# A change to a kernel

A Trainium2 kernel in raw Bass. Each change is traced through the code before it is run; then its result is given, and at the end why.

## The inputs

From the reference program:

~~~python
kernel_name = 'mk_conv_attn_hybrid_d2_conv_nhwc768_r4_42ea50'
~~~

The reference program's inputs, by name, type and shape:

~~~text
x: float32 [8, 16, 16, 192]
L0_conv_n1_w: float32 [192]
L0_conv_n1_b: float32 [192]
L0_conv_qkv_w: float32 [192, 576]
L0_conv_qkv_b: float32 [576]
L0_conv_proj_w: float32 [192, 192]
L0_conv_proj_b: float32 [192]
L0_conv_rel_pos_h: float32 [27, 16]
L0_conv_rel_pos_w: float32 [27, 16]
L0_conv_n2_w: float32 [192]
L0_conv_n2_b: float32 [192]
L0_conv_lin1_w: float32 [192, 768]
L0_conv_lin1_b: float32 [768]
L0_conv_lin2_w: float32 [768, 192]
L0_conv_lin2_b: float32 [192]
L1_attn_W_qkv: float32 [192, 576]
L1_attn_b_qkv: float32 [576]
L1_attn_W_out: float32 [192, 192]
L1_attn_b_out: float32 [192]
L1_ffn_phi: float32 [4, 256, 192]
L1_ffn_w1: float32 [4, 192, 768]
L1_ffn_b1: float32 [4, 768]
L1_ffn_w2: float32 [4, 768, 192]
L1_ffn_b2: float32 [4, 192]
~~~

## The kernel

This version passes the check below. Parts that the changes do not touch are left out, as marked.

~~~python
from contextlib import ExitStack
import concourse.bass as bass
from concourse import mybir
P = 128
F32 = mybir.dt.float32
F32R = mybir.dt.float32r
BF16 = mybir.dt.bfloat16
ALU = mybir.AluOpType
ACT = mybir.ActivationFunctionType
AX = mybir.AxisListType
B, H, W, D = 8, 16, 16, 192
T = H * W
TT = T // P
PAIRS = B // 2
NT = 2 * TT
N = NT * P
R1 = D - P
MLP = 4 * D
MC = MLP // P
WS, NH, HD = 14, 12, 16
G, HG = 3, 4
HP = NH // 2
HALF = WS // 2
QT = HALF * WS
QR = HALF * W
EW = W - WS
EREAL = 2 * H * EW
EPAD = WS * WS - EW * EW
EKEYS = EREAL + EPAD
UH = 2
MAIN = 2 * NH // UH
UNITS = MAIN + NH // UH
OUTS = UNITS // 2
V_BANKS = 7, 6, 5
REL_BANKS = (2, 4, 5, 1), (7, 3, 6, 0)
AH, AD = 3, 64
NE, NS = 4, 256
ST = NE * NS // P
CQ, CK, CV = 0, G * P, 2 * G * P
CL1 = CV + D
CA = CL1 + MLP
CAV = CA + 3 * P
CPHI = CA + 3 * D
CW1 = CPHI + NE * NS
WALL = CW1 + NE * MLP
CHUNK = 256
N1, CQB, CKB, N2, L1B = (2 * G + n for n in (0, 4, 6, 8, 12))
E1B = L1B + MC
NCHUNK = WALL // CHUNK
QKV_CHUNKS = -(-CL1 // CHUNK)
QKV = QKV_CHUNKS * CHUNK
A_CHUNKS = CW1 // CHUNK
L2ROW = 96
VB = 7 * HD
EPS = 1e-5
NEG = -1.0e30
def build(nc, x, xe, wall0, wall1, rel, wp, w2a, w2e, bias_cols, bias_rows, b2r, c_ident, c_keys,
          c_border, c_mask, out):
    with ExitStack() as ctx:
        def sb(name, shape, dt=F32):
            return ctx.enter_context(nc.sbuf_tensor(name, shape, dt))
        def sem(name):
            return ctx.enter_context(nc.semaphore(name))
        xres = sb("xres", [P, B * TT, D])
        ws = sb("ws", [P, 4, CW1], F32R)
        with nc.sbuf_tensor("room", [P, 4 * (WALL - CW1)], F32) as room:
            pass
        wx = sb("wx", [P, 4, WALL - CW1], F32R)
        xs = sb("xs", [P, 3, N + P + 4 * QT], F32R)
        ident = sb("ident", [P, P])
# ... lines 71 to 83 left out
        AREA = 16640
        area = sb("area", [P, AREA])
        ps = ctx.enter_context(nc.psum_tensor("ps", [P, 8, 512], F32))
        def views(spec):
            got, at = [], 0
            for shape in spec:
                size = 1
                for n in shape:
                    size *= n
                v = area[:, at:at + size]
                if len(shape) == 2:
                    v = v.rearrange("p (a b) -> p a b", b=shape[1])
                elif len(shape) == 3:
                    v = v.rearrange("p (a b c) -> p a b c", b=shape[1], c=shape[2])
                elif len(shape) == 4:
                    v = v.rearrange("p (a b c d) -> p a b c d", b=shape[1], c=shape[2], d=shape[3])
                got.append(v)
                at += size
            assert at <= AREA, at
            return got
        (qs, qb, ka, kae, pp, pt, xedge) = views([
            (2 * HP, T), (2 * HP, EREAL), (HP, 2, T), (HP, 2, EKEYS), (3, 2 * UH, EKEYS), (2, 2, 512), (D,)])
        ve = room[:, 0:NT * HP * VB].rearrange("p (t a c) -> p t a c", a=HP, c=VB)
        vee = room[:, NT * HP * VB:(NT + 3) * HP * VB].rearrange("p (t a c) -> p t a c", a=HP, c=VB)
        den = room[:, (NT + 3) * HP * VB:(NT + 3) * HP * VB + 2 * N].rearrange("p (u n) -> p u n", u=2)
        at = (NT + 3) * HP * VB + 2 * N
        relt = room[:, at:at + 2 * W * P].rearrange("p (a b) -> p a b", b=P)
        at += 2 * W * P
        pt2 = room[:, at:at + 4 * 512].rearrange("p (a b c) -> p a b c", a=2, b=2)
        pts = pt[:, 0], pt[:, 1], pt2[:, 0], pt2[:, 1]
        first = pp.rearrange("p a b c -> p (a b c)")[:, 0:2 * QKV].rearrange("p (k c) -> p k c", k=2)
        kc, kec = pt[:, 0, 1, 0:T], pt[:, 1, 0, 0:EKEYS]
        qraw = pp.rearrange("p a b c -> p (a b c)")[:, 0:G * N].rearrange("p (g n) -> p g n", g=G)
        (hT, w2l) = views([(MC, N), (MC, D)])
        CAT = MC * N + MC * D
        (_, cqk, cq2, cv, _, cp, cpt, co) = views([
            (CAT,), (2, 2, N), (2, 2, N), (2 * NT, AH, AD + 1), (376,), (2, 3 * P), (2, 3 * P), (NT, D)])
        CU = 2 * AH
        CUNITS = PAIRS * CU
        (dd, dt_, _, ct, bc, w2x, b2row) = views([
            (2, 2, NE * NS), (4, 2, T), (ST * 2,), (ST, N), (N,), (NE * MC, D), (NE, D)])
        yy = area[:, 0:2 * ST * (D + 1)].rearrange("p (b s d) -> p b s d", b=2, d=D + 1)
        hTd = area[:, 2 * ST * (D + 1):2 * ST * (D + 1) + MC * N].rearrange("p (a b) -> p a b", b=N)
        slots = [ws[:, k, 0:NE * 2 * NS] for k in range(3)]
        dstat = sb("dstat", [P, 5, 2 * ST])
        ncm, csum, rcs = (dstat[:, k, :] for k in range(3))
        pm = dstat[:, 3:5, :].rearrange("p a b -> p (a b)").rearrange("p (n s) -> p n s", s=ST)
        nrm, rrs = sb("nrm", [P, NT]), sb("rrs", [P, NT])
        identb = sb("identb", [P, P], BF16)
        maskb = sb("maskb", [P, P], BF16)
        ot0, ot1 = area[:, AREA - 2 * N:AREA - N], area[:, AREA - N:AREA]
        ld_x, ld_w, ld_c, ld_l2, ld_w2, ld_p, ld_e, ld_q, ld_r = (
            sem(n) for n in ("ld_x", "ld_w", "ld_c", "ld_l2", "ld_w2", "ld_p", "ld_e", "ld_q", "ld_r"))
        setup_dve, setup_pool, setup_act, dve_own, pool_own = (
            sem(n) for n in ("setup_dve", "setup_pool", "setup_act", "dve_own", "pool_own"))
        w_split, q_hi, q_lo = (
            sem(n) for n in ("w_split", "q_hi", "q_lo"))
        ln_mv, ln_rstd, ln_xn, ln_tr, ln_tr_e, ln_xt, ln_xt_e, ln_hi, ln_split = (
            sem(n) for n in ("ln_mv", "ln_rstd", "ln_xn", "ln_tr", "ln_tr_e", "ln_xt", "ln_xt_e", "ln_hi", "ln_split"))
        a_q, a_k, a_v, a_qraw, a_ka, a_kb, a_ve, a_kae, a_rel, a_qa = (
            sem(n) for n in ("a_q", "a_k", "a_v", "a_qraw", "a_ka", "a_kb", "a_ve", "a_kae", "a_rel", "a_qa"))
        a_qw, a_qb, a_xw, a_hi = (
            sem(n) for n in ("a_qw", "a_qb", "a_xw", "a_hi"))
        a_s, a_nm, a_p, a_t, a_pta, a_o, a_own, a_on = (
            sem(n) for n in ("a_s", "a_nm", "a_p", "a_t", "a_pta", "a_o", "a_own", "a_on"))
        o_tr, o_td, o_ta, o_proj, o_res = (
            sem(n) for n in ("o_tr", "o_td", "o_ta", "o_proj", "o_res"))
        b_h, b_gelu, b_y, b_res = (
            sem(n) for n in ("b_h", "b_gelu", "b_y", "b_res"))
        c_qk, c_v, c_qt, c_ve, c_s, c_nm, c_p, c_t, c_pt, c_o = (
            sem(n) for n in ("c_qk", "c_v", "c_qt", "c_ve", "c_s", "c_nm", "c_p", "c_t", "c_pt", "c_o"))
        c_own, c_on = (
            sem(n) for n in ("c_own", "c_on"))
        d_l, d_ra, d_rv, d_rt, d_pm, d_nm, d_bt, d_bc, d_cs, d_ce = (
            sem(n) for n in ("d_l", "d_ra", "d_rv", "d_rt", "d_pm", "d_nm", "d_bt", "d_bc", "d_cs", "d_ce"))
        d_ncm, d_dt, d_rc, d_own, d_dn, d_dtr, d_de, d_da = (
            sem(n) for n in ("d_ncm", "d_dt", "d_rc", "d_own", "d_dn", "d_dtr", "d_de", "d_da"))
        d_st, d_sh, d_ss, d_h, d_gelu, d_y, d_ye, d_o, d_res, stored = (
            sem(n) for n in ("d_st", "d_sh", "d_ss", "d_h", "d_gelu", "d_y", "d_ye", "d_o", "d_res", "stored"))
        mm = nc.tensor.matmul
        def product(out_, wcols, xcols, weights_moving=False):
            x0, x1, x2 = xcols
            c0, c1 = wcols
            w_ = ws[:, :, c0:c1] if c0 < CW1 else wx[:, :, c0 - CW1:c1 - CW1]
            pairs = [(w_[:, 0], x0), (w_[:, 1], x0), (w_[:, 0], x1), (w_[:, 2], x2), (w_[:, 3], x2)]
            for n, (wp_, xp_) in enumerate(pairs):
                l, r = (xp_, wp_) if weights_moving else (wp_, xp_)
                last = mm(out_, l, r, start=n == 0, stop=n == len(pairs) - 1)
            return last
        def xcols(a, b):
            return [xs[:, k, a:b] for k in range(3)]
        def scols(a, b):
            return [s[:, a:b] for s in slots]
        def loop(eng, body):
            with eng.Fori(0, PAIRS - 1) as it:
                body(it, True)
            body(PAIRS - 1, False)
        def unit(u):
            if u < MAIN:
                return QR, 2, 2 * QT, u // HP, u % HP
            return P, 1, EKEYS, None, u - MAIN
        def operands(a):
            return a % 2 * G + a // 2
        from_one = dict(pe=(a_v, a_s, b_y, d_st, d_o, d_y, o_proj), dve=(o_res, b_res, a_on, d_res, d_ye, d_ss),
                        act=(b_gelu, d_gelu, a_pta))
        def start_counts(eng, name):
            for s_ in from_one[name]:
                eng.sem_inc(s_, 1)
        def slot_cols(t, b, h):
            return t.rearrange("p (e b s) -> p e b s", e=NE, b=2)[:, 2 * h:2 * h + 2, b, :]
        gate = [sem(f"gate_{n}") for n in ("pe", "dve", "pool")]
        def gated(eng, n):
            eng.sem_inc(gate[n], 1)
        def position_terms(copy, cols, q):
            got = ps[:, REL_BANKS[cols][q], 0:384]
            got = got.rearrange("p (a y k) -> p a y k", k=4, a=2 * G) if cols else \
                got.rearrange("p (k a x) -> p a k x", k=4, a=2 * G)
            for r in range(HG):
                rows = slice(64 * (r % 2) + 32 * cols, 64 * (r % 2) + 32 * cols + 32)
                to = qs[rows, r // 2 * 2 * G:(r // 2 + 1) * 2 * G].rearrange("p a (y x) -> p a y x", x=W)
                to = to[:, :, :, 4 * q:4 * q + 4] if cols else to[:, :, 4 * q:4 * q + 4, :]
                last = copy(to, got[32 * r:32 * r + 32])
            return last
        block = ctx.enter_context(nc.Block())
        @block.sync
        def _(sp):
            sp.dma_start(xres[:, 0:NT, :], x[0:N].rearrange("(t p) d -> p t d", p=P)).then_inc(ld_x, 16)
            sp.dma_start(xedge, xe[0]).then_inc(ld_x, 16)
            for k, wall in enumerate((wall0, wall1)):
                sp.dma_start(first[:, k], wall[:, 0:QKV]).then_inc(ld_q, 16)
            for dst, src in ((ident[:], c_ident), (bcol[:], bias_cols), (brow[:], bias_rows), (kc, c_keys),
# ... lines 215 to 217 left out
            for r in range(HG):
                q = slice(32 * r, 32 * r + 32)
                sp.dma_start(relt[q, :, q], rel[q]).then_inc(ld_p, 16)
            sp.dma_start(xres[:, NT:, :], x[N:].rearrange("(t p) d -> p t d", p=P)).then_inc(ld_r, 16)
# ... lines 222 to 230 left out
            for it in range(PAIRS):
                sp.wait_ge(d_res, 1 + NT * (it + 1))
                sp.dma_start(out[it * N:(it + 1) * N].rearrange("(t p) d -> p t d", p=P),
                             xres[:, it * NT:(it + 1) * NT, :]).then_inc(stored, 16)
            sp.wait_ge(stored, 16 * PAIRS)
        @block.gpsimd
        def _(pool):
            nc.gpsimd.memset(mhalf[:], -0.5).then_inc(setup_pool, 1)
            pool.wait_ge(setup_pool, 1)
            nc.gpsimd.memset(ot1[R1:P, :], 1.0).then_inc(setup_pool, 1)
            pool.wait_ge(setup_pool, 2)
            nc.gpsimd.memset(relt.rearrange("p a b -> p (a b)"), 0.0).then_inc(setup_pool, 1)
            pool.wait_ge(setup_pool, 3)
            def norm_scale(f, tiles, k):
                pool.wait_ge(ln_mv, f + 1)
                gated(pool, 2)
                nc.gpsimd.tensor_scalar(rstd[:, 0:tiles], mv[:, 0:tiles, 1], EPS, 1.0, ALU.add, ALU.mult)\
                    .then_inc(pool_own, 1)
                pool.wait_ge(pool_own, k)
                nc.gpsimd.tensor_tensor(rstd[:, 0:tiles], rstd[:, 0:tiles], mhalf[:, 0:tiles], ALU.pow)\
                    .then_inc(ln_rstd, 1)
            def split_chunk(c, k, experts=False, final=False):
                pool.wait_ge(ld_w, (c - QKV_CHUNKS) * 32 + 32)
                gated(pool, 2)
                to, cols = ws, bass.ds(c * CHUNK, CHUNK)
                if experts:
                    to, cols = wx, bass.ds(c * CHUNK - CW1, CHUNK)
                nc.gpsimd.tensor_copy(to[:, 0, cols], stage[:, 0, :]).then_inc(pool_own, 1)
                nc.gpsimd.tensor_copy(to[:, 2, cols], stage[:, 1, :]).then_inc(pool_own, 1)
# ... lines 260 to 313 left out
            def dispatch_combine(n):
                for s in range(ST):
                    pool.wait_ge(d_rc, n * ST + s + 1)
                    nc.gpsimd.tensor_tensor(dt_[:, s % 4], dt_[:, s % 4],
                                            rcs[:, 2 * s:2 * s + 2].unsqueeze(2).broadcast_to([P, 2, T]), ALU.mult)\
                        .then_inc(d_dn, 1)
                pool.wait_ge(d_bc, n + 1)
                for s in range(ST):
                    nc.gpsimd.tensor_tensor(ct[:, s, :], ct[:, s, :], bc, ALU.add).then_inc(d_cs, 1)
# ... lines 323 to 337 left out
        def _(dve):
            V = nc.vector
            start_counts(dve, "dve")
            def tiles_of(n, tiles):
                return [xres[:, n * NT + j, :] for j in range(NT)] + ([xedge] if tiles > NT else [])
            def front_norm(f, n, tiles, used=()):
                front_stats(f, n, tiles)
                front_scale(f, n, tiles, range(tiles), used)
            def front_stats(f, n, tiles):
                xt_ = tiles_of(n, tiles)
                if tiles > NT:
                    dve.wait_ge(ld_e, 16 * n)
                for j in range(tiles):
                    last = V.bn_stats(st6[:, j, :], xt_[j])
                last.then_inc(dve_own, 1)
                dve.wait_ge(dve_own, f + 1)
                gated(dve, 1)
                for j in range(tiles):
                    last = V.bn_aggr(mv[:, j, :], st6[:, j, :])
                last.then_inc(ln_mv, 1)
# ... lines 358 to 386 left out
            def residual(it, banks, ready, n0, done):
                for b in range(2):
                    dve.wait_ge(ready, 2 * n0 + b + 2)
                    rows = xres[:, bass.ds(it * NT + 2 * b, 2), :]
                    V.tensor_tensor(rows, ps[:, banks[b], 0:2 * D].rearrange("p (t d) -> p t d", d=D), rows,
                                    ALU.add).then_inc(done, 1)
            def heads(v_):
                return v_.rearrange("p a (b c) -> p a b c", c=HD)[:, :, 0:5:4, :]
# ... lines 395 to 438 left out
            def body_a(it, nxt):
# ... lines 440 to 462 left out
                def sums(d):
                    dve.wait_ge(a_o, it * OUTS + d + 1)
                    n = 2 * QR if 2 * d < MAIN else P
                    V.reciprocal(den[:, d % 2, 0:n], ps[:, 6 + d % 2, 0:n]).then_inc(a_own, 1)
# ... lines 467 to 485 left out
                for u in range(UNITS + 6):
                    if u < UNITS:
# ... lines 488 to 492 left out
                        V.tensor_reduce(nm[0:rows, u % 2, 0:UH * parts],
                                        ps[0:rows, b0:b0 + UH, 0:parts * keys].rearrange("p h (t k) -> p h t k", k=keys),
                                        AX.X, ALU.max, negate=True).then_inc(a_nm, 1)
                    if u >= 6 and u % 2 == 0:
                        sums((u - 6) // 2)
# ... lines 498 to 512 left out
            def body_b(it, nxt):
                front_norm(it + (PAIRS + 1), it + 1 if nxt else 0, NT)
                front_split(it + (PAIRS + 1), NT, (b_h, MC * it + MC))
                residual(it, (4, 5), b_y, it, b_res)
# ... lines 517 to 519 left out
            def front_low(f, used):
                for s_, v_ in used:
                    dve.wait_ge(s_, v_)
                dve.wait_ge(ln_xt, 2 * f + 1)
                V.tensor_tensor(xs[:, 1, 0:N], ps[:, 7, :], xs[:, 0, 0:N].bitcast(F32), ALU.subtract).then_inc(ln_hi, 1)
                dve.wait_ge(ln_xt, 2 * f + 2)
                V.tensor_tensor(xs[R1:P, 2, 0:N], ps[R1:P, 6, :], xs[R1:P, 2, 0:N].bitcast(F32), ALU.subtract)\
                    .then_inc(ln_split, 1)
            def values_out(j, b, bank):
                dve.wait_ge(c_v, 2 * j + b + 1)
                for t in range(2):
                    last = V.tensor_tensor(cv[:, j % 2 * NT + 2 * b + t, :, 0:AD],
                                           ps[:, bank, t * D:t * D + D].rearrange("p (h c) -> p h c", c=AD),
                                           brow[:, 1, :].rearrange("p (h c) -> p h c", c=AD), ALU.add)
                last.then_inc(c_ve, 1)
            def maxima(w):
                dve.wait_ge(c_s, w + 1)
                if w >= 4:
                    dve.wait_ge(c_p, w - 3)
                V.reduce_max(cnm[:, w % 4, 0:1], ps[:, w % 3, 0:P], AX.X, negate=True)
                V.reduce_max(cnm[:, w % 4, 1:2], ps[:, w % 3, P:3 * P], AX.X, negate=True).then_inc(c_nm, 1)
            def normal(w):
                it, u = divmod(w, CU)
                b, h = divmod(u, AH)
                dve.wait_ge(c_o, w + 1)
                if it and h == 0:
                    dve.wait_ge(o_tr, 2 * it + b - 1)
                po = ps[:, 5, 0:2 * (AD + 1)].rearrange("p (t c) -> p t c", c=AD + 1)
                V.reciprocal(rs[:, w % 2, 0:2], po[:, :, AD]).then_inc(c_own, 1)
                dve.wait_ge(c_own, w + 1)
                V.tensor_tensor(co[:, 2 * b:2 * b + 2, AD * h:AD * h + AD], po[:, :, 0:AD],
                                rs[:, w % 2, 0:2].unsqueeze(2).broadcast_to([P, 2, AD]), ALU.mult).then_inc(c_on, 1)
            def image_residual(it, b):
                dve.wait_ge(o_proj, 2 * (PAIRS + it) + b + 2)
                rows = xres[:, it * NT + 2 * b:it * NT + 2 * b + 2, :]
                V.tensor_tensor(rows, ps[:, 7, 0:2 * D].rearrange("p (t d) -> p t d", d=D), rows, ALU.add)\
                    .then_inc(o_res, 1)
            def front_of(j):
                return 2 * PAIRS + j, j % PAIRS, NT
# ... lines 559 to 584 left out
            def body_d(it, nxt):
                for s in range(ST + 5):
                    if s < ST:
# ... lines 588 to 591 left out
                        V.tensor_reduce(ncm[:, 2 * s:2 * s + 2], ct[:, s, :].rearrange("p (b t) -> p b t", b=2),
                                        AX.X, ALU.max, negate=True).then_inc(d_ncm, 1)
                    if 2 <= s < ST + 2:
                        v = s - 2
# ... lines 596 to 598 left out
                        V.tensor_reduce(pm[:, :, v], ps[:, 4 + v % 2, :].rearrange("p (n c) -> p n c", c=P),
                                        AX.X, ALU.max).then_inc(d_pm, 1)
                    if s == ST + 1:
                        dve.wait_ge(d_pm, it * ST + ST)
                        V.tensor_reduce(nrm[:], pm, AX.X, ALU.max, negate=True).then_inc(d_nm, 1)
                    if s >= 5 and s % 2 == 0:
                        dve.wait_ge(d_dtr, it * ST + s - 4)
# ... lines 606 to 609 left out
                for h in range(2):
                    for b in range(2):
                        dve.wait_ge(d_sh, it * 4 + 2 * h + b + 1)
                        bank = 4 * h + 2 * b
                        V.tensor_tensor(slot_cols(slots[1], b, h), ps[:, bank, :].rearrange("p (e s) -> p e s", e=2),
                                        slot_cols(slots[0], b, h).bitcast(F32), ALU.subtract)
                        V.tensor_tensor(slot_cols(slots[2], b, h)[R1:P],
                                        ps[R1:P, bank + 1, :].rearrange("p (e s) -> p e s", e=2),
                                        slot_cols(slots[2], b, h)[R1:P].bitcast(F32), ALU.subtract).then_inc(d_ss, 1)
                if nxt:
                    front_norm(it + (3 * PAIRS + 1), it + 1, NT, [(d_st, 1 + 4 * it + 4)])
                for e in range(NE):
                    for b in range(2):
                        dve.wait_ge(d_y, 1 + it * 2 * NE + 2 * e + b + 1)
                        if e + b == 0:
                            V.memset(yy[:, :, :, D:D + 1], 1.0)
                        V.tensor_tensor(yy[:, b, 2 * e:2 * e + 2, 0:D],
                                        ps[:, 4 + b, 0:2 * D].rearrange("p (s d) -> p s d", d=D),
                                        b2row[:, e, :].unsqueeze(1).broadcast_to([P, 2, D]), ALU.add).then_inc(d_ye, 1)
                    if nxt and e == 3:
                        front_split(it + (3 * PAIRS + 1), NT, (d_l, ST * it + ST))
                for k in range(2):
                    dve.wait_ge(d_o, 1 + it * 2 + k + 1)
                    po = ps[:, 6 + k, 0:2 * (D + 1)].rearrange("p (t c) -> p t c", c=D + 1)
                    V.reciprocal(rrs[:, 2 * k:2 * k + 2], po[:, :, D]).then_inc(d_own, 1)
                    dve.wait_ge(d_own, it * 2 + k + 1)
                    for t in range(2):
                        xt_ = xres[:, it * NT + 2 * k + t, :]
                        V.scalar_tensor_tensor(xt_, po[:, t, 0:D], rrs[:, 2 * k + t:2 * k + t + 1], xt_,
                                               ALU.mult, ALU.add).then_inc(d_res, 1)
            loop(dve, body_d)
        @block.scalar
        def _(act):
            A = nc.scalar
            start_counts(act, "act")
            def front_turned(f, tiles, affine):
                for k in range(3 if tiles > NT else 2):
                    front_turned_part(f, affine, k)
            def front_turned_part(f, affine, k):
                def norm(k):
                    if not affine:
                        return {}
                    return dict(scale=bcol[:, affine + k:affine + k + 1], bias=bcol[:, affine + 2 + k:affine + 3 + k])
                if k == 0:
                    act.wait_ge(ln_split, f)
                if k < 2:
                    act.wait_ge(ln_tr, 2 * f + k + 1)
                    A.activation(xt[:, k, 0:N], ps[:, 7, :], ACT.Identity, **norm(k)).then_inc(ln_xt, 1)
                else:
                    act.wait_ge(ln_tr_e, f + 1)
                    for k in range(2):
                        last = A.activation(xt[:, k, N:N + P], ps[:, 7, k * P:k * P + P], ACT.Identity, **norm(k))
                    last.then_inc(ln_xt_e, 1)
# ... lines 663 to 681 left out
            def body_a(it, nxt):
# ... lines 683 to 696 left out
                for u in range(UNITS + 2):
                    if u >= 2:
# ... lines 699 to 702 left out
                        if v >= 4:
                            act.wait_ge(a_o, it * OUTS + v // 2 - 1)
                        A.activation(pts[v % 4][0:half, :, 0:wide], ps[0:half, 4:6, 0:wide], ACT.Copy)\
                            .then_inc(a_pta, 1)
                    if u < UNITS:
# ... lines 708 to 711 left out
                        for k in range(UH * parts):
                            c0 = k % parts * keys
                            last = A.activation(pp[0:rows, u % 3, k, 0:keys],
                                                ps[0:rows, UH * (u % 2) + k // parts, c0:c0 + keys],
                                                ACT.Exp, bias=nm[0:rows, u % 2, k:k + 1])
                        last.then_inc(a_p, 1)
# ... lines 718 to 721 left out
            def body_b(it, nxt):
                act.wait_ge(b_y, 1 + it * 2)
                for m in range(MC):
                    act.wait_ge(b_h, it * MC + m + 1)
                    A.activation(hT[:, m, :], ps[:, m % 4, :], ACT.Gelu, bias=bcol[:, L1B + m:L1B + m + 1])\
                        .then_inc(b_gelu, 1)
                front_turned(it + (PAIRS + 1), NT, N2 if nxt else 0)
            loop(act, body_b)
            def keys_out(j, k, bank):
                act.wait_ge(c_qk, 3 * j + k + 1)
                if j >= 2:
                    act.wait_ge(c_s, CU * (j - 1))
                if k == 0:
                    A.activation(cqk[:, j % 2, 0, :], ps[:, bank, :], ACT.Identity, scale=AD ** -0.5,
                                 bias=bcol[:, CQB:CQB + 1]).then_inc(c_qt, 1)
                elif k == 1:
                    A.activation(cqk[:, j % 2, 1, :], ps[:, bank, :], ACT.Identity, bias=bcol[:, CKB:CKB + 1])\
                        .then_inc(c_qt, 1)
                else:
                    A.activation(cq2[0:AD, j % 2, 0, :], ps[0:AD, bank, :], ACT.Identity, scale=AD ** -0.5,
                                 bias=bcol[0:AD, CQB + 1:CQB + 2])
                    A.activation(cq2[0:AD, j % 2, 1, :], ps[AD:P, bank, :], ACT.Identity, bias=bcol[AD:P, CKB + 1:CKB + 2])\
                        .then_inc(c_qt, 1)
            def exponentials(w):
                act.wait_ge(c_nm, w + 1)
                if w >= 2:
                    act.wait_ge(c_t, w - 1)
                A.activation(cp[:, w % 2, 0:P], ps[:, w % 3, 0:P], ACT.Exp, bias=cnm[:, w % 4, 0:1])
                A.activation(cp[:, w % 2, P:3 * P], ps[:, w % 3, P:3 * P], ACT.Exp, bias=cnm[:, w % 4, 1:2])\
                    .then_inc(c_p, 1)
            def turned_out(w):
                act.wait_ge(c_t, w + 1)
                if w >= 2:
                    act.wait_ge(c_o, w - 1)
                A.activation(cpt[:, w % 2, :], ps[:, 3 + w % 2, 0:3 * P], ACT.Copy).then_inc(c_pt, 1)
            def front_high(f, k, last_v):
                if k == 0:
                    act.wait_ge(c_v, last_v)
                act.wait_ge(ln_tr, 2 * f + k + 1)
                A.activation(xs[:, 2 * k, 0:N], ps[:, 7 - k, :], ACT.Copy).then_inc(ln_xt, 1)
            def image_out(it, b):
                act.wait_ge(o_tr, 2 * it + b + 1)
                if it:
                    act.wait_ge(o_proj, 2 * (PAIRS + it - 1) + b + 2)
                A.activation(ot0[:, T * b:T * b + T], ps[:, 7, 0:T], ACT.Copy)
                A.activation(ot1[0:R1, T * b:T * b + T], ps[0:R1, 7, T:2 * T], ACT.Copy).then_inc(o_ta, 1)
            for k in range(3):
                keys_out(0, k, (6, 7, 2)[k])
# ... lines 770 to 773 left out
                if w + 1 < CUNITS:
                    exponentials(w + 1)
                if turn:
                    front_high(2 * PAIRS + it + 1, 0, 2 * it + 2)
                if more and u in (2, 3):
                    keys_out(it + 1, 2 * u - 4, 6)
                turned_out(w)
                if turn:
                    front_high(2 * PAIRS + it + 1, 1, 2 * it + 2)
                if more and u == 2:
                    keys_out(it + 1, 1, 7)
                if u == 1 and it:
                    image_out(it - 1, 1)
                if u == 4:
                    image_out(it, 0)
            image_out(PAIRS - 1, 1)
            def body_d(it, nxt):
                for s in range(ST + 4):
                    if s < ST and s % 2 == 0:
                        act.wait_ge(d_l, it * ST + s + 1)
                        A.activation(ct[:, s, :], ps[:, s % 4, :], ACT.Copy).then_inc(d_ra, 1)
                    if 1 <= s <= ST:
                        v = s - 1
                        act.wait_ge(d_ncm, it * ST + v + 1)
                        if v >= 4:
                            act.wait_ge(d_dtr, it * ST + v - 3)
                        for b in range(2):
                            last = A.activation(dt_[:, v % 4, b, :], ct[:, v, b * T:b * T + T], ACT.Exp,
                                                bias=ncm[:, 2 * v + b:2 * v + b + 1],
                                                accum_out=csum[:, 2 * v + b:2 * v + b + 1])
                        last.then_inc(d_dt, 1)
                    if s >= 5 and s % 2:
                        act.wait_ge(d_dtr, it * ST + s - 4)
                        A.activation(dd[:, :, :, (s - 5) * P:(s - 4) * P],
                                     ps[:, 6, :].rearrange("p (b j c) -> p b j c", b=2, c=P), ACT.Copy)\
                            .then_inc(d_da, 1)
                for h in range(2):
                    for b in range(2):
                        act.wait_ge(d_st, 1 + it * 4 + 2 * h + b + 1)
                        bank = 4 * h + 2 * b
                        A.activation(slot_cols(slots[0], b, h), ps[:, bank, :].rearrange("p (e s) -> p e s", e=2), ACT.Copy)
                        A.activation(slot_cols(slots[2], b, h), ps[:, bank + 1, :].rearrange("p (e s) -> p e s", e=2),
                                     ACT.Copy).then_inc(d_sh, 1)
                for e in range(NE):
                    if nxt and e in (1, 2):
                        front_turned_part(it + (3 * PAIRS + 1), 0, e - 1)
                    act.wait_ge(d_y, 1 + it * 2 * NE + 2 * e)
                    for m in range(MC):
                        act.wait_ge(d_h, it * NE * MC + e * MC + m + 1)
                        A.activation(hTd[:, m, :], ps[:, (e * MC + m) % 4, :], ACT.Gelu_apprx_tanh,
                                     bias=bcol[:, E1B + e * MC + m:E1B + e * MC + m + 1]).then_inc(d_gelu, 1)
                for s in range(ST):
                    act.wait_ge(d_cs, it * ST + s + 1)
                    A.activation(ct[:, s, :], ct[:, s, :], ACT.Exp).then_inc(d_ce, 1)
            loop(act, body_d)
        @block.tensor
        def _(pe):
            tr = nc.tensor.transpose
            start_counts(pe, "pe")
            def front_turn(f, tiles):
                for k in range(3 if tiles > NT else 2):
                    front_turn_part(f, k)
            def front_turn_part(f, k, *free):
                if k == 0:
                    pe.wait_ge(ln_xn, f + 1)
                    for s_, v_ in free:
                        pe.wait_ge(s_, v_)
                pe.wait_ge(ln_xt, 2 * f + k)
                if k < 2:
                    for j in range(NT):
                        last = tr(ps[:, 7, j * P:j * P + P], xn[:, j, k * P:k * P + P], ident[:])
                    last.then_inc(ln_tr, 1)
                else:
                    for k in range(2):
                        last = tr(ps[:, 7, k * P:k * P + P], xn[:, NT, k * P:k * P + P], ident[:])
                    last.then_inc(ln_tr_e, 1)
            pe.wait_ge(ld_c, 16 * 6)
            front_turn(0, NT + 1)
            pe.wait_ge(ld_p, 16 * HG)
            pe.wait_ge(q_hi, 1)
            pe.wait_ge(q_lo, 1)
            def scores_full(u, i, h):
                for t in range(2):
                    for k in range(UH):
                        q = slice(64 * k, 64 * k + 64)
                        keys = ka[q, operands(h), i, :].rearrange("p (y x) -> p y x", x=W)[:, 0:WS, 0:WS]
                        last = mm(ps[0:QR, UH * (u % 2) + k, 2 * QT * t:2 * QT * t + 2 * QT],
                                  qs[q, 2 * operands(h) + i, QR * t:QR * t + QR], keys, start=True, stop=True)
                return last
            def scores_border(u, h):
                for i in range(2):
                    for k in range(UH):
                        q = slice(64 * k, 64 * k + 64)
                        last = mm(ps[64 * i:64 * i + 64, UH * (u % 2) + k, 0:EKEYS],
                                  qb[q, 2 * operands(h) + i, :], kae[q, operands(h), i, :], start=True, stop=True)
                return last
            def values(d, n):
                rows, parts, keys, i, h = unit(2 * d)
                at, vc = n * parts * rows, slice(n * 3 * HD, n * 3 * HD + 4 * HD)
                for k in range(2) if parts == 2 else ((2, 0, 1), (0, 1, 2))[n]:
                    for p in range(2):
                        o, turned = ps[64 * p:64 * p + 64, 6 + d % 2, :], pts[(2 * d + p) % 4]
                        if parts == 2:
                            last = mm(o[:, 0:2 * QR], ve[0:QT, 2 * i + k, h + p, vc], turned[0:QT, k, at:at + 2 * QR],
                                      start=n + k == 0, stop=n + k == 2)
                        elif k == 2:
                            last = mm(o[:, 0:P], vee[:, 2, h + p, vc], turned[:, 1, at:at + P], start=n == 0, stop=n == 1)
                        else:
                            part = slice(64 * k, 64 * k + 64)
                            last = mm(o[:, part], vee[:, k, h + p, vc], turned[:, 0, at + 64 * k:at + 64 * k + 64],
                                      start=False, stop=False)
                return last
            def queries(g):
                product(ps[:, g, :], (CQ + g * P, CQ + g * P + P), xcols(0, N)).then_inc(a_q, 1)
            def keys_of(g):
                product(ps[:, 3 + g, :], (CK + g * P, CK + g * P + P), xcols(0, N)).then_inc(a_k, 1)
            def body_a(it, nxt):
                pe.wait_ge(o_res, 1 + it * 2)
                pe.wait_ge(a_qraw, it * G + 3)
                gated(pe, 0)
                q4 = qraw.rearrange("p g (i t) -> p (g i) t", i=2)
                for step in range(4):
# ... lines 896 to 900 left out
                    if step:
                        gated(pe, 0)
                    for k in range(4):
                        at = 4 * step + k
                        for cols in range(2):
                            rows = q4.rearrange("p a (y x) -> p a y x", x=W)
                            to = ps[:, REL_BANKS[cols][step], 0:384]
                            to = to.rearrange("p (a y k) -> p k a y", k=4, a=2 * G)[:, k] if cols else \
                                to[:, 96 * k:96 * k + 96]
                            last = mm(to, relt[:, W * cols + at, :],
                                      rows[:, :, :, at] if cols else rows[:, :, at, :], start=True, stop=True)
                    last.then_inc(a_rel, 1)
                pe.wait_ge(a_xw, it * 3 + 3)
                for i in range(2):
                    pe.wait_ge(a_qw, it * 4 + 1 + 2 * i)
                    gated(pe, 0)
                    for t in range(2):
                        at = N + P + (2 * i + t) * QT
                        last = product(ps[0:QT, V_BANKS[i], t * D:t * D + D], (CV, CV + D), xcols(at, at + QT), True)
                    last.then_inc(a_v, 1)
                pe.wait_ge(a_qa, it * 4 + 3)
                gated(pe, 0)
                product(ps[:, V_BANKS[2], 0:D], (CV, CV + D), xcols(N, N + P), True).then_inc(a_v, 1)
                base = it * UNITS
                for u in range(UNITS + 4):
# ... lines 926 to 981 left out
            def project(which, banks):
                for j in range(NT):
                    dst = ps[:, banks[j // 2], (j % 2) * D:(j % 2) * D + D]
                    mm(dst, ot0[:, j * P:j * P + P], wproj[:, which, 0, :], start=True, stop=False)
                    last = mm(dst, ot1[0:R1 + 1, j * P:j * P + P], wproj[0:R1 + 1, which, 1, :], start=False, stop=True)
                    if j % 2:
                        last.then_inc(o_proj, 1)
# ... lines 989 to 1000 left out
            def body_b(it, nxt):
                pe.wait_ge(ln_split, it + (PAIRS + 1))
                for m in range(MC):
                    pe.wait_ge(b_gelu, 1 + it * MC + max(0, m - 3))
                    product(ps[:, m % 4, :], (CL1 + m * P, CL1 + m * P + P), xcols(0, N)).then_inc(b_h, 1)
                front_turn_part(it + (PAIRS + 1), 0)
                pe.wait_ge(ld_l2, 16)
# ... lines 1008 to 1020 left out
            loop(pe, body_b)
            def keys(j, k, bank):
                product(ps[:, bank, :], (CA + k * P, CA + k * P + P), xcols(0, N)).then_inc(c_qk, 1)
            def image_values(b, bank):
                for t in range(2):
                    at = (2 * b + t) * P
                    last = product(ps[:, bank, t * D:t * D + D], (CAV, CAV + D), xcols(at, at + P), True)
                last.then_inc(c_v, 1)
            def scores(w):
# ... lines 1030 to 1044 left out
                mm(bank[:, P:3 * P], q[:, t0 + P:t0 + T], k[:, t0:t0 + T], start=True, stop=False)
                mm(bank[:, 2 * P:3 * P], identb[:], maskb[:], start=False, stop=True).then_inc(c_s, 1)
            def turning(w):
                if w < 2:
                    pe.wait_ge(c_ve, w + 1)
                else:
                    pe.wait_ge(c_pt, w - 1)
                pe.wait_ge(c_p, w + 1)
                for k in range(3):
                    last = tr(ps[:, 3 + w % 2, k * P:k * P + P], cp[:, w % 2, k * P:k * P + P], ident[:])
                last.then_inc(c_t, 1)
# ... lines 1056 to 1068 left out
            def image_turn(it, b):
                pe.wait_ge(c_on, CU * it + AH * b + AH)
                for t in range(2):
                    tr(ps[:, 7, t * P:t * P + P], co[:, 2 * b + t, 0:P], ident[:])
                for t in range(2):
                    last = tr(ps[0:R1, 7, T + t * P:T + t * P + P], co[:, 2 * b + t, P:D], ident[:])
                last.then_inc(o_tr, 1)
            def image_project(it, b):
                pe.wait_ge(o_ta, 2 * it + b + 1)
                for j in (2 * b, 2 * b + 1):
                    dst = ps[:, 7, (j % 2) * D:(j % 2) * D + D]
                    mm(dst, ot0[:, j * P:j * P + P], wproj[:, 1, 0, :], start=True, stop=False)
                    last = mm(dst, ot1[0:R1 + 1, j * P:j * P + P], wproj[0:R1 + 1, 1, 1, :], start=False, stop=True)
                last.then_inc(o_proj, 1)
            def next_turn(f, k):
                for n in range(NT):
                    last = tr(ps[:, 7 - k, n * P:n * P + P], xn[:, n, k * P:k * P + P], ident[:])
                last.then_inc(ln_tr, 1)
# ... lines 1087 to 1149 left out
            def body_d(it, nxt):
                pe.wait_ge(ln_split, it + (3 * PAIRS + 1))
                def to_slots(b, h):
                    for part in range(2):
                        for j in range(2):
                            last = mm(ps[:, 4 * h + 2 * b + part, :], xn[:, 2 * b + j, part * P:part * P + P],
                                      dd[:, b, j, 512 * h:512 * h + 512], start=j == 0, stop=j == 1)
                    last.then_inc(d_st, 1)
                for s in range(ST + 4):
                    if s < ST:
                        if s >= 4:
                            pe.wait_ge(d_rv if s % 2 else d_ra, it * 4 + s // 2 - 1)
                        product(ps[:, s % 4, :], (CPHI + s * P, CPHI + s * P + P), xcols(0, N)).then_inc(d_l, 1)
                    if 1 <= s <= ST:
                        v = s - 1
                        pe.wait_ge(d_rv if v % 2 else d_ra, it * 4 + v // 2 + 1)
                        if v >= 2:
                            pe.wait_ge(d_pm, it * ST + v - 1)
                        for n in range(NT):
                            last = tr(ps[:, 4 + v % 2, n * P:n * P + P], ct[:, v, n * P:n * P + P], ident[:])
                        last.then_inc(d_rt, 1)
                    if s >= 4:
                        v = s - 4
                        if v == 0:
                            pe.wait_ge(o_res, 1 + 4 * PAIRS)
                            pe.wait_ge(d_res, 1 + it * NT)
                        pe.wait_ge(d_dn, it * ST + v + 1)
                        if v >= 2:
                            pe.wait_ge(d_de if v % 2 else d_da, it * 4 + v // 2)
                        for n in range(NT):
                            last = tr(ps[:, 6 + v % 2, n * P:n * P + P],
                                      dt_[:, v % 4, n // 2, n % 2 * P:n % 2 * P + P], ident[:])
                        last.then_inc(d_dtr, 1)
                    if s in (ST, ST + 1):
                        if s == ST:
                            pe.wait_ge(d_de, it * 4 + 2)
                            pe.wait_ge(d_da, it * 4 + 2)
                            gated(pe, 0)
                        to_slots(s - ST, 0)
                pe.wait_ge(d_nm, it + 1)
                for n in range(NT):
                    last = tr(ps[:, 4, n * P:n * P + P], nrm[:, n:n + 1].broadcast_to([P, P]), ident[:])
                last.then_inc(d_bt, 1)
                pe.wait_ge(d_bc, it + 1)
                pe.wait_ge(d_de, it * 4 + 4)
                pe.wait_ge(d_da, it * 4 + 4)
                gated(pe, 0)
                for b in range(2):
                    to_slots(b, 1)
                pe.wait_ge(ld_w2, 32)
                pe.wait_ge(w_split, NCHUNK - QKV_CHUNKS)
                pe.wait_ge(d_ss, 1 + it * 4 + 2)
                for e in range(NE):
                    for m in range(MC):
                        if e == 0 and m == 2:
                            pe.wait_ge(d_ss, 1 + it * 4 + 4)
                        pe.wait_ge(d_gelu, 1 + it * NE * MC + max(0, e * MC + m - 3))
                        product(ps[:, (e * MC + m) % 4, :], (CW1 + (e * MC + m) * P, CW1 + (e * MC + m) * P + P),
                                scols(512 * e, 512 * e + 512)).then_inc(d_h, 1)
                    pe.wait_ge(d_gelu, 1 + it * NE * MC + e * MC + MC - 1)
                    pe.wait_ge(d_ye, 1 + it * 2 * NE + 2 * e)
                    for b in range(2):
                        for s in range(2):
                            for m in range(MC):
                                if b + s == 0 and m == MC - 1:
                                    pe.wait_ge(d_gelu, 1 + it * NE * MC + e * MC + MC)
                                last = mm(ps[:, 4 + b, s * D:s * D + D], hTd[:, m, b * T + s * P:b * T + s * P + P],
                                          w2x[:, e * MC + m, :], start=m == 0, stop=m == MC - 1)
                        last.then_inc(d_y, 1)
                    if nxt and e < 2:
                        front_turn_part(it + (3 * PAIRS + 1), e)
                pe.wait_ge(d_ye, 1 + it * 2 * NE + 2 * NE - 2)
                for n in range(NT):
                    for s in range(ST):
                        if n == 0:
                            pe.wait_ge(d_ce, it * ST + s + 1)
                        if n == 0 and s == ST - 2:
                            pe.wait_ge(d_ye, 1 + it * 2 * NE + 2 * NE)
                        last = mm(ps[:, 6 + n // 2, (n % 2) * (D + 1):(n % 2 + 1) * (D + 1)], ct[:, s, n * P:n * P + P],
                                  yy[:, n // 2, s, :], start=s == 0, stop=s == ST - 1)
                    if n % 2:
                        last.then_inc(d_o, 1)
            loop(pe, body_d)
INPUTS = ("x", "xe", "wall0", "wall1", "rel", "wp", "w2a", "w2e", "bias_cols", "bias_rows", "b2r", "c_ident", "c_keys",
          "c_border", "c_mask")
def lay_out(v):
    import numpy as np
    f = np.float32
    v = {k.replace("L0_conv_", "c_").replace("L1_attn_", "a_").replace("L1_ffn_", "f_"): np.asarray(a)
         for k, a in v.items()}
    x = v["x"]
    border = np.concatenate([x[:, :, WS:W].reshape(B, -1, D), x[:, WS:H].reshape(B, -1, D)], 1)
    def spread(w):
        out = np.zeros((w.shape[0], G, HG, 32), f)
        out[..., 0:HD] = w.reshape(-1, G, HG, HD)
        return out.reshape(w.shape[0], G * P)
    qkv, aq = v["c_qkv_w"], v["a_W_qkv"]
    wall = np.concatenate([
        spread(qkv[:, 0:D]), spread(qkv[:, D:2 * D]), qkv[:, 2 * D:], v["c_lin1_w"],
        aq[:, 0:P], aq[:, D:D + P], aq[:, P:D], aq[:, D + P:2 * D], aq[:, 2 * D:],
        v["f_phi"].reshape(NE * NS, D).T, v["f_w1"].transpose(1, 0, 2).reshape(D, NE * MLP)], 1)
    rel = np.zeros((HG, 32, 2, W, 32), f)
    for c in range(HD):
        rel[:, c, 0, :, c] = 1
    for y in range(W):
        for k in range(WS):
            rel[:, 0:HD, 0, y, HD + k] = v["c_rel_pos_h"][y % WS - k + WS - 1]
            rel[:, 0:HD, 1, y, HD + k] = v["c_rel_pos_w"][y % WS - k + WS - 1]
        rel[:, HD, :, y, 30 + (y >= WS)] = 1
    wp = np.zeros((P, 2, 2, D), f)
    for n, (w, b) in enumerate(((v["c_proj_w"], v["c_proj_b"]), (v["a_W_out"], v["a_b_out"]))):
        wp[:, n, 0], wp[0:R1, n, 1], wp[R1, n, 1] = w[0:P], w[P:], b
    wp[L2ROW, 0, 1] = v["c_lin2_b"]
    cols = np.zeros((P, 48), f)
# ... lines 1264 to 1266 left out
    cols[:, G:2 * G] = spread(cb[None, D:2 * D]).reshape(G, P).T
    for at, w, b in ((N1, v["c_n1_w"], v["c_n1_b"]), (N2, v["c_n2_w"], v["c_n2_b"])):
        cols[:, at], cols[:, at + 1] = w[0:P], np.concatenate([w[P:], w[P:]])
        cols[:, at + 2], cols[:, at + 3] = b[0:P], np.concatenate([b[P:], b[P:]])
    cols[:, CQB], cols[0:AD, CQB + 1] = ab[0:P], ab[P:D]
    cols[:, CKB], cols[AD:P, CKB + 1] = ab[D:D + P], ab[D + P:2 * D]
    cols[:, L1B:L1B + MC] = v["c_lin1_b"].reshape(MC, P).T
    cols[:, E1B:E1B + NE * MC] = v["f_b1"].reshape(NE * MC, P).T
    rows = np.concatenate([cb[None, 2 * D:], ab[None, 2 * D:], v["f_b2"]])
    def key(y, xx, y0=0, y1=0, x0=0, x1=0):
        got = np.zeros((2, 64), f)
        got[:, HD + y % WS] = got[:, 32 + HD + xx % WS] = 1
        got[:, 30], got[:, 31], got[:, 62], got[:, 63] = y0 * NEG, y1 * NEG, x0 * NEG, x1 * NEG
        return got.reshape(P)
    def real(y, xx):
        if y < WS and xx < WS:
            return key(y, xx)
        return key(y, xx, y0=y >= WS, y1=y < WS, x0=xx >= WS, x1=xx < WS)
# ... lines 1285 to 1290 left out
    got = dict(
        x=x.reshape(B * T, D), xe=border.reshape(PAIRS, P, D), wall0=wall[0:P],
        wall1=np.concatenate([wall[P:], wall[P:]]),
        rel=rel.reshape(P, 2 * W, 32), wp=wp, w2a=v["c_lin2_w"].reshape(MC, P, D).transpose(1, 0, 2),
        w2e=v["f_w2"].reshape(NE * MC, P, D).transpose(1, 0, 2), bias_cols=cols,
        bias_rows=np.broadcast_to(rows[None, 0:2], (P, 2, D)), b2r=np.broadcast_to(rows[None, 2:], (P, NE, D)),
        c_ident=np.eye(P, dtype=f),
        c_keys=ckeys, c_border=cborder, c_mask=mask)
    return {k: np.ascontiguousarray(a) for k, a in got.items()}
def kernel(**inputs):
    import concourse.bacc as bacc
    from concourse.bass_utils import run_bass_kernel_spmd
    laid = lay_out(inputs)
    nc = bacc.Bacc("TRN2", target_bir_lowering=False, num_devices=1)
    args = {k: nc.dram_tensor("in_" + k, laid[k].shape, F32, kind="ExternalInput").ap() for k in INPUTS}
    out = nc.dram_tensor("out", (B * T, D), F32, kind="ExternalOutput").ap()
    build(nc, **args, out=out)
    r = run_bass_kernel_spmd(nc, [{"in_" + k: laid[k] for k in INPUTS}], core_ids=[0])
    return r.results[0]["out"].reshape(B, H, W, D)
~~~

## The check

Each version is built for the chip and then run in the instruction-level simulator with its race detector on. The run must end, and the outputs must be finite and agree with the reference within bounds. A version can fail by a data race, a semaphore race, a deadlock, NaN or inf, wrong values, a read of memory that it has not written, or a refusal by the build. The simulator fills memory that was never written with NaN and refuses most reads of bytes that still belong to an earlier tile.

## Change 1, to the kernel above

~~~diff
--- before.py
+++ after.py
@@ -125,6 +125,7 @@
         yy = area[:, 0:2 * ST * (D + 1)].rearrange("p (b s d) -> p b s d", b=2, d=D + 1)
         hTd = area[:, 2 * ST * (D + 1):2 * ST * (D + 1) + MC * N].rearrange("p (a b) -> p a b", b=N)
         slots = [ws[:, k, 0:NE * 2 * NS] for k in range(3)]
+        slots_again = ws[:, 3, 0:NE * 2 * NS]
         dstat = sb("dstat", [P, 5, 2 * ST])
         ncm, csum, rcs = (dstat[:, k, :] for k in range(3))
         pm = dstat[:, 3:5, :].rearrange("p a b -> p (a b)").rearrange("p (n s) -> p n s", s=ST)
@@ -158,8 +159,8 @@
             sem(n) for n in ("d_l", "d_ra", "d_rv", "d_rt", "d_pm", "d_nm", "d_bt", "d_bc", "d_cs", "d_ce"))
         d_ncm, d_dt, d_rc, d_own, d_dn, d_dtr, d_de, d_da = (
             sem(n) for n in ("d_ncm", "d_dt", "d_rc", "d_own", "d_dn", "d_dtr", "d_de", "d_da"))
-        d_st, d_sh, d_ss, d_h, d_gelu, d_y, d_ye, d_o, d_res, stored = (
-            sem(n) for n in ("d_st", "d_sh", "d_ss", "d_h", "d_gelu", "d_y", "d_ye", "d_o", "d_res", "stored"))
+        d_st, d_sh, d_ss, d_h, d_gelu, d_y, d_ye, d_o, d_res, stored, d_sa = (
+            sem(n) for n in ("d_st", "d_sh", "d_ss", "d_h", "d_gelu", "d_y", "d_ye", "d_o", "d_res", "stored", "d_sa"))
         mm = nc.tensor.matmul
         def product(out_, wcols, xcols, weights_moving=False):
             x0, x1, x2 = xcols
@@ -814,6 +815,8 @@
                         A.activation(slot_cols(slots[0], b, h), ps[:, bank, :].rearrange("p (e s) -> p e s", e=2), ACT.Copy)
                         A.activation(slot_cols(slots[2], b, h), ps[:, bank + 1, :].rearrange("p (e s) -> p e s", e=2),
                                      ACT.Copy).then_inc(d_sh, 1)
+                        A.activation(slot_cols(slots_again, b, h)[R1:P],
+                                     ps[R1:P, bank + 1, :].rearrange("p (e s) -> p e s", e=2), ACT.Copy).then_inc(d_sa, 1)
                 for e in range(NE):
                     if nxt and e in (1, 2):
                         front_turned_part(it + (3 * PAIRS + 1), 0, e - 1)
@@ -1199,20 +1202,35 @@
                 pe.wait_ge(ld_w2, 32)
                 pe.wait_ge(w_split, NCHUNK - QKV_CHUNKS)
                 pe.wait_ge(d_ss, 1 + it * 4 + 2)
+                def hidden(e, m):
+                    if e == 0 and m == 0:
+                        pe.wait_ge(d_sa, it * 4 + 2)
+                        gated(pe, 0)
+                    if e == 0 and m == 2:
+                        pe.wait_ge(d_ss, 1 + it * 4 + 4)
+                        pe.wait_ge(d_sa, it * 4 + 4)
+                        gated(pe, 0)
+                    c0, c1 = 512 * e, 512 * e + 512
+                    pe.wait_ge(d_gelu, 1 + it * NE * MC + max(0, e * MC + m - 2))
+                    gated(pe, 0)
+                    for n in range(2):
+                        bank, at = ps[:, (e * MC + m + n) % 4, :], (e * MC + m + n) * P
+                        for w_, x_ in ((0, 0), (1, 0), (0, 1), (2, 2)):
+                            mm(bank, wx[:, w_, at:at + P], slots[x_][:, c0:c1], start=w_ + x_ == 0, stop=False)
+                    for n, rows in enumerate((slice(0, R1), slice(R1, P))):
+                        bank, at = ps[:, (e * MC + m + n) % 4, :], (e * MC + m + n) * P
+                        x_ = slots_again if n else slots[2]
+                        mm(bank, wx[rows, 3, at:at + P], x_[rows, c0:c1], start=False, stop=True).then_inc(d_h, 1)
                 for e in range(NE):
-                    for m in range(MC):
-                        if e == 0 and m == 2:
-                            pe.wait_ge(d_ss, 1 + it * 4 + 4)
-                        pe.wait_ge(d_gelu, 1 + it * NE * MC + max(0, e * MC + m - 3))
-                        product(ps[:, (e * MC + m) % 4, :], (CW1 + (e * MC + m) * P, CW1 + (e * MC + m) * P + P),
-                                scols(512 * e, 512 * e + 512)).then_inc(d_h, 1)
-                    pe.wait_ge(d_gelu, 1 + it * NE * MC + e * MC + MC - 1)
+                    for m in range(0, MC, 2):
+                        hidden(e, m)
                     pe.wait_ge(d_ye, 1 + it * 2 * NE + 2 * e)
                     for b in range(2):
                         for s in range(2):
                             for m in range(MC):
-                                if b + s == 0 and m == MC - 1:
-                                    pe.wait_ge(d_gelu, 1 + it * NE * MC + e * MC + MC)
+                                if b + s == 0 and m >= MC - 3:
+                                    pe.wait_ge(d_gelu, 1 + it * NE * MC + e * MC + m + 1)
+                                    gated(pe, 0)
                                 last = mm(ps[:, 4 + b, s * D:s * D + D], hTd[:, m, b * T + s * P:b * T + s * P + P],
                                           w2x[:, e * MC + m, :], start=m == 0, stop=m == MC - 1)
                         last.then_inc(d_y, 1)
~~~

### Trace

1. The hunks in order:
   - A new view `slots_again = ws[:, 3, 0:NE * 2 * NS]`, columns 0 to 2047 of plane 3 of `ws`.
   - A new semaphore `d_sa`.
   - In ScalarE's `body_d`, a third activation per (h, b) copies `ps[R1:P, bank + 1, :]` into `slots_again[R1:P]` and increments `d_sa`.
   - In TensorE's `body_d`, `hidden(e, m)` handles two hidden tiles at once in banks `(e*MC+m)%4` and the next one. It waits on `d_sa`, `d_ss` and `d_gelu`.
   - The wait on `d_gelu` for `e * MC + MC - 1` before the second product is removed. The wait inside the `m` loop is now taken for `m >= MC - 3`, with value `m + 1`.

2. Space and overlap of `slots_again`. D = 192 gives CL1 = 960, CA = 1728, CPHI = 2304 and CW1 = 3328. The view ends at column 2048, below CPHI, so the phi columns that `body_d` still multiplies are untouched. TensorE read the older weights in these columns earlier on its own queue. ScalarE writes only after `d_st`, which a later TensorE matmul increments, and the Trainium skill's TensorE page states that matmuls complete in program order. The overwrite is ordered.

3. Are the rows that get read also written? `hidden` reads `slots_again` only with `rows = slice(R1, P)`, rows 64 to 127, exactly those written. For each h and b, `slot_cols` covers experts 2h and 2h+1, image b. The wait for `it * 4 + 2` covers experts 0 and 1, and the wait for `it * 4 + 4` covers the rest before e = 0, m = 2. `d_sa` is not in `start_counts`, so bases without the 1 are right. The view is F32R and ScalarE writes it in that dtype.

4. Values of `hidden`. The five original pairs are (0,0), (1,0), (0,1), (2,2), (3,2). The first four remain, and `start=w_ + x_ == 0` holds only for (0,0). The fifth becomes a 64-row matmul: rows 0:64 of plane 3 with the high part, or rows 64:128 with the new copy of the high part. `wall1` repeats the same 64 rows of weights in both halves. The lines that write plane 3 are left out; if it is split alike in both halves, only the low-times-low term is dropped. The two half-row matmuls go to different banks.

5. The pair's bank reuse. For tile i = 6e + m the banks are i%4 and (i+1)%4, last used by tiles i-4 and i-3. `d_gelu` starts at 1, and after the Gelu of tile j it is 1 + 24·it + j + 1. Clearing tile i-3 needs 1 + 24·it + i - 2, which is what `max(0, e * MC + m - 2)` gives. For i = 4 the wait is 3, so tiles 0 and 1 are done. At i = 22 it is 21, so tiles 0 to 19 are done. `d_h` is incremented once per tile in tile order, matching ScalarE's count.

6. Is the second product still ordered behind each Gelu? It reads `hTd[:, m, ...]` for m = 0 to 5. MC is 768/128 = 6. In the old code the wait for `e * MC + MC - 1` meant that tiles 0 to 4 of the expert were done, and m = 5 had its own wait. In the new code the `m` loop waits only where `m >= MC - 3`, that is m = 3, 4, 5, for counts 6e+4, 6e+5 and 6e+6 above the base.

7. What covers m = 0, 1, 2 then? The last call is `hidden(e, 4)`, which waited for 1 + 24·it + 6e + 2. That count is reached when the Gelu of tile 6e + 1 finishes. So `hTd[:, 0]` and `hTd[:, 1]` are covered, while `hTd[:, 2]` needs 6e + 3, which no wait asks for.
   - For it = 0, e = 0: TensorE has waited for `d_gelu` >= 3. The read of `hTd[:, 2, 0:128]` needs 4. The next wait, at m = 3, is for 5, after that read has been issued.
   - For e = 1: the wait was 1 + 8 = 9, and tile 8 needs 10.
   - For e = 3: the wait was 1 + 20 = 21, and tile 20 needs 22.

8. Could another wait close it? `d_ye` for `1 + it * 2 * NE + 2 * e` concerns outputs of earlier experts: DVE increments it after `d_y` of expert e-1, which says nothing about a Gelu of expert e. For e = 0 it is 1, met at the start in the first trip. `d_sa` and `d_ss` are earlier in the chain. The bank waits of `hidden(e, 4)` reuse the banks of tiles 6e and 6e + 1, not 6e + 2. ScalarE writes `hTd[:, 2]` through the activation that increments `d_gelu`, and nothing else joins that write to the TensorE read. The pair is unordered for every expert in every trip.

9. A second place: ScalarE increments `d_sh` on its second activation, and the new third activation then reads `ps[R1:P, bank + 1]`. DVE, released by `d_sh`, reads `bank` and then `ps[R1:P, bank + 1]` as well. No wait of DVE names `d_sa`. The Trainium skill's PSUM page says that two engines on one bank and quadrant collide, reads against reads included. By its rates DVE's first subtraction takes about as long as the third copy, so an actual overlap is uncertain, but no semaphore excludes it.

10. Deadlock check: ScalarE's Gelu of tile 6e + 4 needs `d_h`, which TensorE increments before the second product. The waits at m = 3 to 5 are for Gelus of tiles already produced. The run can end.

11. Weighing: the missing wait on `hTd[:, 2]` is present on every schedule as an unordered write and read between ScalarE and TensorE. The shared PSUM bank of step 9 is a second unordered pair, of the same class and earlier in the trip. Layout, counts and bank reuse hold. The forecast is that the race detector stops this version with a data race. Wrong values are a lesser possibility, since the detector should report first.

Verdict before the run: it fails with a data race (chance of passing: 4 in 100).

### Result

The version failed with a data race.

~~~text
PsumBankConflict: PSUM bank conflict (core 0): DVE READ(ps) and the earlier Activation READ(ps) both use PSUM bank 1, partitions 64-95, and nothing orders them: the earlier instruction is Activation instruction #625 and engine DVE is only synchronized with Activation instructions through #624.
Prior Instruction I-2968 : ACT Activation out=[dt.float32r@ws_set+861952:[[13312, 64], [512, 2], [1, 256]]] in=[dt.float32@ps_set+262656:[[4096, 64], [1, 512]], 0, 1, 0] func=ActivationFunctionType.Copy  update:S[d_sa]++1
Current Instruction I-1793 : DVE TensorTensor out=[dt.float32r@ws_set+858624:[[13312, 64], [512, 2], [1, 256]]] in=[dt.float32@ps_set+262656:[[4096, 64], [1, 512]], dt.float32@ws_set+858624:[[13312, 64], [512, 2], [1, 256]]] op=AluOpType.subtract  update:S[d_ss]++1
~~~

## Trying a fix

Step 9 found it: bank 1 is `bank + 1` for h = b = 0. Activation #625 is the third copy, updating `d_sa`; DVE's `d_sh` wait reaches only #624. DVE must wait for `d_sa`. Step 7's missing wait for `hTd[:, 2]` is mended too.

~~~diff
--- before.py
+++ after.py
@@ -611,5 +611,5 @@
                 for h in range(2):
                     for b in range(2):
-                        dve.wait_ge(d_sh, it * 4 + 2 * h + b + 1)
+                        dve.wait_ge(d_sa, it * 4 + 2 * h + b + 1)
                         bank = 4 * h + 2 * b
                         V.tensor_tensor(slot_cols(slots[1], b, h), ps[:, bank, :].rearrange("p (e s) -> p e s", e=2),
@@ -1229,5 +1229,5 @@
                         for s in range(2):
                             for m in range(MC):
-                                if b + s == 0 and m >= MC - 3:
+                                if b + s == 0 and m >= MC - 4:
                                     pe.wait_ge(d_gelu, 1 + it * NE * MC + e * MC + m + 1)
                                     gated(pe, 0)
~~~

`d_sa` rises once per (h, b) like `d_sh`, after both earlier copies on the same engine, so the old base holds and `d_ss` now also follows the third bank read. For m = 2 the `d_gelu` wait asks for 6e + 3 Gelus above the base, a tile already produced, so no cycle arises. Remaining risks are the left-out split of plane 3, on which the values rest, and the half-row matmuls. Chance of passing: 85 in 100.

The patched version passed the check.

The pass confirms the bank order and, within the check, the plane 3 values that the forecast rested on left-out lines; the patched version was not run on a chip. The patch cures the fault. DVE's first subtraction gives up its overlap with the third copy. "DVE must wait for `d_sa`" is too strong: `d_sh` on the third copy would also serve. No printed line waits on `d_sh` now. No run tested the `MC - 4` hunk alone.

## Why change 1 failed

The rule that decides the case is the check's, and the Trainium skill's PSUM page gives it for the chip: accesses of two engines to one bank and quadrant need an order, even where both only read. Before the change `d_sh` sat on ScalarE's last read of the bank pair, so DVE's wait covered every copy.

The missing wait on `hTd[:, 2]` falls under another rule: a count covers a read only if it includes the write of that tile. Before the change, the wait for `e * MC + MC - 1` covered tiles 0 to 4 of the expert.

On a chip the bank pair can do harm: the same page says that ScalarE and VectorE reads of one bank and quadrant at once raise `PSUM_COLLISION` and return wrong data. Whether the two overlap in time here was not run.

The trace in hindsight. The forecast class, a data race, was right, but the outcome was reached mainly by another cause: step 11 ranked `hTd[:, 2]` first, and the message names the pair of step 9. That step had the real cause in full. Step 11 itself calls the bank pair "earlier in the trip".

Steps 6 to 8 hold when recounted. The message does not name their pair; the `MC - 4` bound of the patched version covers it, so no run shows that pair reported by itself.

Step 4 rested on left-out lines for plane 3; the patched version keeps that arithmetic, which settles the values for the check.

To carry over. When an engine gains another read of a PSUM bank after the instruction that releases a second engine, check that the new read is also ordered against that engine's accesses to the same bank and quadrant, by its wait or in another way, even if both only read.
